# A change to a kernel

A Trainium2 kernel in raw Bass for eight cores. Each change is traced through the code before it is run; then its result is given, and at the end why.

## The inputs

The reference program's inputs, by name, type and shape, before any split over the cores:

~~~text
L0_attn_x: float32 [8, 4096, 1024]
L0_attn_W_in: float32 [1024, 1024]
L0_attn_W_alpha: float32 [1024, 1024]
L0_attn_b_alpha: float32 [1024]
L0_attn_W_beta: float32 [1024, 1024]
L0_attn_b_beta: float32 [1024]
L0_attn_W_v: float32 [1024, 1024]
L0_attn_b_v: float32 [1024]
L0_attn_W_out: float32 [1024, 1024]
L0_ffn_gamma1: float32 [1024]
L0_ffn_Wq: float32 [1024, 1024]
L0_ffn_bq: float32 [1024]
L0_ffn_Wdown: float32 [1024, 64]
L0_ffn_bdown: float32 [64]
L0_ffn_Wup: float32 [64, 2048]
L0_ffn_bup: float32 [2048]
L0_ffn_Wo: float32 [1024, 1024]
L0_ffn_bo: float32 [1024]
L0_ffn_gamma2: float32 [1024]
L0_ffn_Wg: float32 [1024, 8]
L0_ffn_bg: float32 [8]
L0_ffn_We: float32 [8, 1024, 1024]
~~~

## The kernel

This version passes the check below. Parts that the changes do not touch are left out, as marked.

~~~python
import contextlib
import numpy as np
import concourse.bass as bass
import concourse.mybir as mybir
from concourse.alu_op_type import AluOpType as OP
from concourse.bass_utils import run_bass_kernel_spmd
F32 = mybir.dt.float32
BF16 = mybir.dt.bfloat16
AF = mybir.ActivationFunctionType
AX = mybir.AxisListType.X
D = 1024
NCH = 8
TT = 512
NB = 4
# ... lines 15 to 20 left out
W0 = 2
NM = 3
NE = 3
NPL = 64
NEV = 18
LA = 5
def n_plain(tau):
    return NPL if tau < W0 else 16 if tau == NT - 1 else 0
# ... lines 29 to 36 left out
def plain_base(tau):
    return sum(n_plain(q) for q in range(tau))
# ... lines 39 to 63 left out
def n_wo(t):
    return npieces(t - 1) - n_abv(t) - n_t2(t) - 2 - sum(n_s0(t)) - sum(a + b for a, b in n_att(t)) - n_end(t)
def split_unit(n):
    tau = 0
# ... lines 68 to 76 left out
    return tau, NEU + 4 * pr + (F_T2, F_T1, F_T4, F_T3)[i - 1], (i - 1, F_PAIRS.index(pr))
# ... lines 78 to 84 left out
def form_unit(g, which):
    tau = g // 2
    return ubase(tau) + 4 * PAIRS[tau].index(F_PAIRS[g]) + POS[which]
def form_halves(g, form):
    return 8 * g + 2 * F_ORDER.index(form) + 2
# ... lines 90 to 115 left out
def prep_of(tau, op, sl):
    every = [p for q in range(npieces(tau)) for p in preps(tau, q)]
    return prep_base(tau) + every.index((op, sl)) + 1
# ... lines 119 to 124 left out
def build_program():
# ... lines 126 to 131 left out
    xin = dram_in("x", [T, D])
    xout = nc.dram_tensor("out", [T, D], F32, kind="ExternalOutput").ap()
# ... lines 134 to 139 left out
    bo_d = dram_in("bo", [128, D])
    bgb_d = dram_in("bgb", [128, 32])
    idb_d = dram_in("idb", [128, 128], BF16)
# ... lines 143 to 152 left out
    tm = sb("tm", [128, 4096], BF16)
    F1 = sb("F1", [128, 4096], BF16)
# ... lines 155 to 159 left out
    X = sb("X", [128, 8192], BF16)
    Y = sb("Y", [128, 8192], BF16)
# ... lines 162 to 173 left out
    bob = sb("bob", [128, D], F32)
    bgb = sb("bgbs", [128, 32], F32)
    idb = sb("idbs", [128, 128], BF16)
# ... lines 177 to 186 left out
    xT = X[:, 0:4096]
    Xf = X[:, :].bitcast(F32)
    tm1 = Y[:, 4096:8192]
# ... lines 190 to 208 left out
    bk = [ctx.enter_context(nc.psum_tensor(f"bank{i}", [128, 512], F32)) for i in range(8)]
    bkb = [b[:, :].bitcast(BF16) for b in bk]
    s_c1, s_c2, s_bo = sem("s_const1"), sem("s_const2"), sem("s_bo")
    s_sw = sem("s_smallw")
    s_xb = [sem(f"s_xb{i}") for i in range(NB)]
# ... lines 214 to 219 left out
    s_xq = [sem(f"s_xq{i}") for i in range(NB)]
# ... lines 221 to 229 left out
    a_z, a_q, a_vv, a_p, a_o = sem("a_z"), sem("a_q"), sem("a_vv"), sem("a_p"), sem("a_o")
    a_r3, a_h2, a_ge, a_l1, a_l1a = sem("a_r3"), sem("a_h2"), sem("a_ge"), sem("a_l1"), sem("a_l1a")
    v_set, v_t1, v_sc, v_g, v_x1 = sem("v_set"), sem("v_t1"), sem("v_sc"), sem("v_g"), sem("v_x1")
    v_st2, v_nm2, v_t2, v_k, v_vd = sem("v_st2"), sem("v_nm2"), sem("v_t2"), sem("v_k"), sem("v_vd")
    v_mx, v_rs, v_ptv, v_o, v_u = sem("v_mx"), sem("v_rs"), sem("v_ptv"), sem("v_o"), sem("v_u")
    v_nb3, v_t3, v_gm, v_gt = sem("v_nb3"), sem("v_t3"), sem("v_gm"), sem("v_gt")
    v_st1, v_nm1, v_ev, v_xu = sem("v_st1"), sem("v_nm1"), sem("v_ev"), sem("v_xu")
    v_pr, v_gtc, v_ec = sem("v_pr"), sem("v_gtc"), sem("v_ec")
    p_gt, s_gw, s_gb, a_u = sem("p_gt"), sem("s_gw"), sem("s_gb"), sem("a_u")
    g_set, g_pn, v_fm = sem("g_set"), sem("g_pn"), sem("v_fm")
    s_t1, s_t2, s_wd, g_wd = sem("s_t1"), sem("s_t2"), sem("s_wd"), sem("g_wd")
# ... lines 241 to 243 left out
    def orow(t, j, hl, r):
        oT = tm if t == 0 else F1
# ... lines 246 to 253 left out
    def gt_bank(t):
        return bkb[7 if t < NT - 1 else 3]
    def wbank(t, mc):
        return bk[(4 + mc % 2, 6 + mc % 2, (6, 7, 4, 5)[mc % 4])[min(t, 2)]]
    def t3bank(t, p):
        return bkb[(4, 5, 7, 2)[p] if t == 0 else p]
    def sp_prog(sync):
        sync.dma_start(out=cpf[:, :], in_=cpf_d).then_inc(s_c1, 16)
        sync.dma_start(out=cph[:, :], in_=cph_d).then_inc(s_c1, 16)
        sync.dma_start(out=idb[:, :], in_=idb_d).then_inc(s_c1, 16)
        for b in range(NB):
            sync.dma_start(out=xs[0][:, b * D:(b + 1) * D],
# ... lines 266 to 276 left out
                sync.wait_ge(s_cv[u], 16)
            sync.dma_start(out=wm[idx % NM][:, :],
                           in_=wscr[u * 128:(u + 1) * 128, :]).then_inc(s_wm[idx % NM], 16)
        def load_e(idx):
            if idx >= ubase(NT):
                return
            tau, u, form = split_unit(idx)
            if idx == 0:
                sync.wait_ge(p_wout, 16)
                sync.wait_ge(s_cv[8], 16)
            elif idx < NE:
                sync.wait_ge(c_cm, 2 * NMU)
            if idx < NEU:
                sync.wait_ge(s_ce[u], 16)
            if form is not None and tau == W0:
                sync.wait_ge(s_fo[form[0]], 16 * form[1] + 16)
            if idx >= NE and halves_before_reload(idx - NE):
                sync.wait_ge(v_fm, halves_before_reload(idx - NE))
            u += NMU
            sync.dma_start(out=we[idx % NE][:, :],
                           in_=wscr[u * 128:(u + 1) * 128, :]).then_inc(s_we[idx % NE], 16)
        def load_x(t):
            sl = t % 2
            if t >= 2:
                sync.wait_ge(s_o[sl], 64 * (t // 2))
            sync.dma_start(out=xs[sl][:, :].rearrange("p (b f) -> p b f", f=D),
                           in_=xin[t * TT:(t + 1) * TT, :].rearrange("(b p) f -> p b f", p=128)
                           ).then_inc(s_x[sl], 16)
        def load_xl(t, b):
            if b >= 2:
                sync.wait_ge(a_l1a, t * 4 + b - 1)
            sync.dma_start(out=xst[b % 2], in_=xin[t * TT + b * 128:t * TT + (b + 1) * 128, :]
                           ).then_inc(s_xl[b % 2], 16)
        def xt_out(t):
            for b in range(NB):
                sync.wait_ge(a_l1a, t * 4 + b + 1)
                sync.dma_start(out=xT.rearrange("p (k n) -> p k n", n=TT)[:, :, b * 128:(b + 1) * 128],
                               in_=tm[:, b * D:(b + 1) * D], transpose=True).then_inc(s_t1, 16)
        done = [0]
        def store(tau, b):
            sync.dma_start(out=xout[tau * TT + b * 128:tau * TT + (b + 1) * 128, :],
                           in_=xs[tau % 2][:, b * D:(b + 1) * D]).then_inc(s_o[tau % 2], 16)
        def ec(t, n):
            tau = t - 1
            for _ in range(n):
                p = done[0]
                done[0] += 1
                k = p - pbase(tau)
                if k % 4 == 3 if k < n_plain(tau) else k % 2 == 1:
# ... lines 326 to 334 stand in the diff
                    store(tau, 2)
                    store(tau, 3)
                if k == npieces(tau) - 1:
                    for tb in range(2):
                        sync.wait_ge(v_ev, ev_count(tau, 6, tb))
                        store(tau, tb)
        sync.wait_ge(s_xb[2], 16)
        load_x(1)
        sync.wait_ge(c_cm, 20)
        for u in range(12):
            wb(u)
        for u in range(2, 6):
            sync.wait_ge(s_cv[u], 16)
        sync.wait_ge(p_abv, 24 + 16)
        sync.dma_start(out=qt[64:72, :], in_=qm_d).then_inc(s_c2, 16)
        sync.dma_start(out=kt[64:72, :], in_=km_d).then_inc(s_c2, 16)
        sync.dma_start(out=bgb[:, :], in_=bgb_d).then_inc(s_c2, 16)
        sync.wait_ge(g_wd, 1)
        sync.dma_start(out=bob[:, :], in_=bo_d).then_inc(s_bo, 16)
        wb(12)
        wb(13)
        for i in range(NE):
            load_e(i)
        for t in range(1, NT):
            m0 = t * NMU
            if t >= 2:
                for i in range(6):
                    sync.wait_ge(p_abv, t * 24 + 4 * i + 4)
                    load_m(m0 + 5 + i)
                ec(t, n_abv(t))
                for b in range(NB):
                    sync.wait_ge(a_h, t * 4 + b + 1)
                    sync.dma_start(out=F2[:, :].rearrange("p (k n) -> p k n", n=TT)[:, :, b * 128:(b + 1) * 128],
                                   in_=tm[:, b * D:(b + 1) * D], transpose=True).then_inc(s_t2, 16)
                load_m(m0 + 11)
                load_m(m0 + 12)
                ec(t, 2)
                if t + 1 < NT:
                    load_xl(t + 1, 0)
                    load_xl(t + 1, 1)
                ec(t, n_t2(t) - 2)
            else:
                sync.wait_ge(v_xu, 4)
                load_xl(2, 0)
                load_xl(2, 1)
            ec(t, 1)
            sync.wait_ge(p_wq, t * 8 + 4)
            load_m(m0 + 13)
            ec(t, 1)
            sync.wait_ge(p_wq, t * 8 + 8)
            load_m(m0 + 14)
            ec(t, sum(n_s0(t)))
            for j in range(16):
                ec(t, sum(n_att(t)[j]))
                if t + 1 < NT:
                    if j in (3, 6):
                        load_xl(t + 1, 1 + j // 3)
                    if j == 14 and t > W0:
# ... lines 393 to 405 stand in the diff
                load_m(m0 + 17)
                sync.wait_ge(p_win, t * 8 + 8 + 8)
                load_m(m0 + 18)
                if t + 1 > W0 and t + 2 < NT:
                    if t == W0:
                        sync.wait_ge(s_fo[F_T2], 64)
                    for b in range(NB):
                        sync.dma_start(out=Xf[:, b * D:(b + 1) * D],
                                       in_=xin[(t + 2) * TT + b * 128:(t + 2) * TT + (b + 1) * 128, :]
                                       ).then_inc(s_xq[b], 16)
            ec(t, n_end(t))
        ec(NT, npieces(NT - 1))
        sync.wait_ge(s_o[0], 64 * 4)
        sync.wait_ge(s_o[1], 64 * 4)
    def pool_prog(gp):
        g1b = cpf[:, C_G1:C_G1 + 8].rearrange("p (k o) -> p k o", o=1).broadcast_to((128, 8, 128))
        def ld(h):
            u, hf = h // 2, h % 2
            gp.dma_start(out=stgh[h % 4],
                         in_=wall_d[u * 128:(u + 1) * 128, hf * 2048:(hf + 1) * 2048]).then_inc(s_ld[h % 4], 16)
        def cm(u):
            for hf in range(2):
                h = 2 * u + hf
                gp.wait_ge(s_ld[h % 4], 16 * (h // 4 + 1))
                wh = w0s[u][:, hf * 2048:(hf + 1) * 2048]
                if u in (10, 11):
                    for m in range(2):
                        o = gp.tensor_tensor(wh[:, m * 1024:(m + 1) * 1024].rearrange("p (k n) -> p k n", n=128),
                                             stgh[h % 4][:, m * 1024:(m + 1) * 1024]
                                             .rearrange("p (k n) -> p k n", n=128), g1b, OP.mult)
                    o.then_inc(c_cm, 1)
                else:
                    gp.tensor_copy(wh, stgh[h % 4]).then_inc(c_cm, 1)
                gp.wait_ge(c_cm, h + 1)
                if h + 4 < 2 * NMU:
                    ld(h + 4)
        def ce(n):
            e = plain_unit(0, n)
            u = NMU + e
            gp.dma_start(out=wscr[u * 128:(u + 1) * 128, :],
                         in_=wall_d[u * 128:(u + 1) * 128, :]).then_inc(s_ce[e], 16)
        def fstore(g):
            for form in F_ORDER:
                u = NMU + NEU + 4 * F_PAIRS[g] + form
                gp.wait_ge(v_fm, form_halves(g, form))
                gp.dma_start(out=wscr[u * 128:(u + 1) * 128, :],
                             in_=fbuf[form][:, :]).then_inc(s_fo[form], 16)
        def pnorm(t, j):
# ... lines 454 to 527 left out
    def pe_prog(pe):
        done = [0]
        def ec_plain(tau, k):
# ... lines 531 to 537 left out
            if k >= n_banks(tau) or tau == 1:
                pe.wait_ge(v_ec, plain_base(tau) + k - n_banks(tau) + 1)
# ... lines 540 to 544 left out
                               start=(kc == 0), stop=(kc == NCH - 1))
            mm.then_inc(p_ec, 1)
        def ec_block(tau, k):
            ui = unit_of(tau, k)
            i, sl = block_of(tau, k)
            pr, tb = sl // 2, sl % 2
            new = pr == first_pair(tau)
            if i == 0 and new:
                pe.wait_ge(v_gtc, tau - W0 + 1)
                if n_plain(tau):
                    pe.wait_ge(v_ec, plain_base(tau) + 13 + tb)
            if tb == 0:
                pe.wait_ge(s_we[ui % NE], 16 * (ui // NE + 1))
            if new and i == 1:
                pe.wait_ge(a_u, 2 * (tau - W0) + tb + 1)
            elif new and i > 1:
                pe.wait_ge(v_ev, free_count(tau, i - 1, tb))
            if i != 2:
                pe.wait_ge(v_pr, prep_count(tau, k))
            hs = Y if i in IN_Y else X
            for kc in range(NCH):
                mm = pe.matmul(bk[6 + tb][:, :], hs[:, sl * 1024 + kc * 128:sl * 1024 + (kc + 1) * 128],
                               we[ui % NE][:, kc * 512:(kc + 1) * 512],
                               start=(new and kc == 0), stop=(pr == 3 and kc == NCH - 1))
            mm.then_inc(p_ec, 1)
        def ec(t, n):
            tau = t - 1
            for _ in range(n):
                k = done[0] - pbase(tau)
                (ec_plain if k < n_plain(tau) else ec_block)(tau, k)
                done[0] += 1
        def pieces_out(tau):
            if tau < W0:
                pe.wait_ge(v_ec, plain_base(tau + 1))
            else:
                pe.wait_ge(v_ev, NEV * (tau - W0 + 1))
        def gate_t(tau):
            pe.wait_ge(v_gt, tau + 1)
            for b in range(NB):
                mm = pe.transpose(gt_bank(tau)[0:12, b * 128:(b + 1) * 128], gat[:, b * 12:(b + 1) * 12], idb[:, :])
            mm.then_inc(p_gt, 1)
        def wait_m(t, u):
            idx = t * NMU + u
            if t < 2:
                pe.wait_ge(c_cm, 2 * u + 2)
                return w0s[u]
            pe.wait_ge(s_wm[idx % NM], 16 * len(range(idx, 2 * NMU - 1, -NM)))
            return wm[idx % NM]
        def t1(t, parts):
            for p in parts:
                if p == 0:
# ... lines 596 to 607 stand in the diff
            for mc in range(NCH):
                if mc % 4 == 0:
# ... lines 610 to 617 stand in the diff
                for kc in range(NCH):
                    if t == 1 and mc == 0 and kc == 0:
                        pe.wait_ge(v_t1, 8)
                    if t == 0 and mc == 0 and kc % 2 == 0:
                        pe.wait_ge(v_t1, kc // 2 + 1)
                    mm = pe.matmul(wbank(t, mc)[:, :],
                                   w[:, (mc % 4) * 1024 + kc * 128:(mc % 4) * 1024 + (kc + 1) * 128],
                                   xin_t[:, kc * 512:(kc + 1) * 512],
                                   start=(kc == 0), stop=(kc == NCH - 1))
                mm.then_inc(p_win, 1)
                if t >= 2 and mc == 5:
                    t3(t - 1)
        def abv(t):
            for ci in range(24):
                mc, j = ci // 3, ci % 3
                if ci % 4 == 0:
                    w = wait_m(t, 2 + ci // 4)
                if t < 2 and ci == 0:
                    pe.wait_ge(a_xp, t * 8 + 8)
                if t >= 2 and ci < 4:
                    pe.wait_ge(v_t3, (t - 1) * 8 + 2 * ci + 2)
                if t == 1 and ci in (0, 3):
                    pe.wait_ge(v_x1, 7 if ci == 0 else 8)
                if mc >= 2:
                    pe.wait_ge(a_abv, t * 24 + ci - 5)
                for kc in range(NCH):
                    if t >= 2 and ci == 0:
                        pe.wait_ge(a_xp, t * 8 + kc + 1)
                    mm = pe.matmul(bk[(mc % 2) * 3 + j][:, :],
                                   w[:, (ci % 4) * 1024 + kc * 128:(ci % 4) * 1024 + (kc + 1) * 128],
                                   (F2 if t < 2 else tm)[:, kc * 512:(kc + 1) * 512],
                                   start=(kc == 0), stop=(kc == NCH - 1))
                mm.then_inc(p_abv, 1)
                if t >= 2 and ci == 1:
                    gate(t - 1)
                if t - 1 >= W0:
                    if ci == 6:
                        gate_t(t - 1)
                if t == 0:
                    if ci == 8:
                        t1(1, (0, 1))
                    if ci == 14:
                        t1(1, (2, 3))
                if t == 1:
                    if ci == 14:
                        t2(0, (0, 1))
                    if ci == 20:
                        t2(0, (2, 3))
                    if ci == 23:
                        wdn(0)
        def wout(t, u):
# ... lines 669 to 680 left out
            for kc in range(NCH):
                mm = pe.matmul(b[:, :], F1[:, kc * 512 + tb * 128:kc * 512 + (tb + 1) * 128],
# ... lines 683 to 685 left out
        def t2(t, parts):
            h = F1 if t == 1 else tm
            for p in parts:
                if p == 0:
                    pe.wait_ge(a_h, t * 4 + 4)
                    if t == 1:
                        pe.wait_ge(v_o, 16)
                        pe.wait_ge(a_o, 16)
                if t == 0:
                    bb = bkb[6 + p % 2]
                    if p >= 2:
                        pe.wait_ge(v_t2, 2 * p - 2)
                else:
                    bb = bkb[(4, 5, 0, 1)[p]]
                for q in range(2):
                    for b in range(NB):
                        kc = 2 * p + q
                        mm = pe.transpose(bb[:, q * 512 + b * 128:q * 512 + (b + 1) * 128],
                                          h[:, b * D + kc * 128:b * D + (kc + 1) * 128], idb[:, :])
                mm.then_inc(p_t2, 1)
        def wdn(t):
            hT = tm1 if t == 0 else F2
# ... lines 708 to 721 left out
        def wq(t):
            hT = tm1 if t == 0 else F2
            if t == 0:
                pe.wait_ge(a_abv, 48 - 3)
            for mc in range(NCH + 1):
# ... lines 727 to 762 left out
                if t >= 1 and mc in (2, 5):
                    ec(t, 1)
# ... lines 765 to 778 left out
        def pv(t, j):
            pe.wait_ge(v_ptv, t * 16 + j + 1)
            if j >= 2:
                pe.wait_ge(v_o, t * 16 + j - 1)
                pe.wait_ge(a_o, t * 16 + j - 1)
            bo = bk[4 + j % 2]
            for g in range(4):
                mm = pe.matmul(bo[:, g * 128:(g + 1) * 128],
                               ptv[j % 2][:, 512 + (g // 2) * 128:512 + (g // 2 + 1) * 128],
                               ptv[j % 2][:, g * 128:(g + 1) * 128], start=True, stop=True)
            mm.then_inc(p_o, 1)
        def att(t):
            if t >= 1:
                ec(t, n_s0(t)[0])
            score(t, 0)
            if t >= 1:
                ec(t, n_s0(t)[1])
            score(t, 1)
            if t >= 1:
                ec(t, n_s0(t)[2])
            for j in range(16):
                if j + 2 < 16:
                    score(t, j + 2)
                if t >= 1:
                    ec(t, n_att(t)[j][0])
                if j >= 1:
                    pv(t, j - 1)
                if j == 0:
                    pe.wait_ge(a_vv, t * 8 + 8)
                    pe.wait_ge(v_vd, t * 8 + 8)
                if j >= 2:
                    pe.wait_ge(v_ptv, t * 16 + j - 1)
                pe.wait_ge(g_pn, t * 16 + j + 1)
                bb = bkb[2 + j % 2]
                for p in range(2):
                    pe.transpose(bb[:, 512 + p * 128:512 + (p + 1) * 128],
                                 vt[:, (2 * j + p) * 128:(2 * j + p + 1) * 128], idb[:, :])
                for g in range(4):
                    mm = pe.transpose(bb[:, g * 128:(g + 1) * 128],
                                      pb[j % 3][:, g * 128:(g + 1) * 128], idb[:, :])
                mm.then_inc(p_ptv, 1)
                if t >= 1:
                    ec(t, n_att(t)[j][1])
                elif j < 8:
                    wout(1, j)
            pv(t, 15)
        def wo(t):
            oT = tm if t == 0 else F1
            w0 = wait_m(t, 12)
            w1 = wait_m(t, 13)
            for u in range(8):
                tb, half = u // 2, u % 2
                if u == 0:
                    pe.wait_ge(v_o, t * 16 + 16)
                    pe.wait_ge(a_o, t * 16 + 16)
                if t == 0 and u in (2, 3):
                    pe.wait_ge(v_t2, 10 + 2 * u)
                if u >= 4:
                    pe.wait_ge(v_u, t * 8 + u - 3)
                for kc in range(NCH):
                    mm = pe.matmul(bk[(u + 2) % 4][:, :],
                                   oT[:, kc * 512 + tb * 128:kc * 512 + (tb + 1) * 128],
                                   (w1 if half else w0)[:, kc * 512:(kc + 1) * 512],
                                   start=(kc == 0), stop=(kc == NCH - 1))
                mm.then_inc(p_wo, 1)
        def t3(t):
            for p in range(4):
                if p == 0:
                    pe.wait_ge(a_h2, t * 4 + 4)
                bb = t3bank(t, p)
                h2 = F1 if t == 0 else F2
                for q in range(2):
                    for b in range(NB):
                        kc = 2 * p + q
                        mm = pe.transpose(bb[:, q * 512 + b * 128:q * 512 + (b + 1) * 128],
                                          h2[:, b * D + kc * 128:b * D + (kc + 1) * 128], idb[:, :])
                mm.then_inc(p_t3, 1)
        def gate(t):
            pe.wait_ge(v_t3, t * 8 + 8)
            for b in range(NB):
                for kc in range(NCH):
                    mm = pe.matmul(gate_bank(t)[:, b * 8:(b + 1) * 8],
                                   h2T[:, kc * 512 + b * 128:kc * 512 + (b + 1) * 128],
                                   wgb[:, kc * 8:(kc + 1) * 8],
                                   start=(kc == 0), stop=(kc == NCH - 1))
            mm.then_inc(p_gate, 1)
        pe.wait_ge(s_c1, 48)
        t1(0, range(4))
        win(0)
        abv(0)
        win(1)
        for u in range(8):
            wout(0, u)
        abv(1)
        wq(0)
        att(0)
        t2(1, range(4))
        wo(0)
        wdn(1)
        for t in range(1, NT):
            if t >= 2:
                abv(t)
                ec(t, n_abv(t))
                for u in range(8):
                    wout(t, u)
                ec(t, n_t2(t))
# ... lines 885 to 891 stand in the diff
        ec(NT - 1, n_end(NT - 1))
        t3(NT - 1)
        ec(NT, 2)
        gate(NT - 1)
        ec(NT, 2)
        gate_t(NT - 1)
        ec(NT, npieces(NT - 1) - 4)
    def act_prog(s):
        def load_set(i):
            s.add_instruction(mybir.InstLoadActFuncSet(
                name=nc.get_next_instruction_name(), act_func_set_id=i, ins=[], outs=[]))
        def ln1_rstd(t):
            s.wait_ge(v_st1, t + 1 if t < 2 else t + 7)
            s.activation(out=sml[:, L1:L1 + 4],
                         in_=st1[:, :].rearrange("p (b k) -> p k b", k=2)[:, 1, :],
                         func=AF.Ln, bias=cpf[:, C_E1:C_E1 + 1])
            s.drain()
            s.activation(out=sml[:, R1:R1 + 4], in_=sml[:, L1:L1 + 4], func=AF.Exp,
                         scale=-0.5).then_inc(a_l1, 1)
        def ln1_app(t, b):
            if b == 0:
                s.wait_ge(v_nm1, t + 1)
                if t == 1:
                    s.wait_ge(p_t1, 4)
            s.activation(out=tm1[:, b * D:(b + 1) * D], in_=xs[t][:, b * D:(b + 1) * D],
                         func=AF.Identity, scale=sml[:, R1 + b:R1 + b + 1],
                         bias=sml[:, N1 + b:N1 + b + 1]).then_inc(a_l1a, 1)
        def ln1b_rstd(t, b):
            s.wait_ge(v_st1, 4 * t - 6 + b + 1)
            s.activation(out=sml[:, L1 + b:L1 + b + 1], in_=st1[:, 2 * b + 1:2 * b + 2],
                         func=AF.Ln, bias=cpf[:, C_E1:C_E1 + 1])
            s.drain()
            s.activation(out=sml[:, R1 + b:R1 + b + 1], in_=sml[:, L1 + b:L1 + b + 1], func=AF.Exp,
                         scale=-0.5).then_inc(a_l1, 1)
        def ln1b_app(t, b):
            s.wait_ge(v_nm1, 4 * t - 6 + b + 1 if t <= W0 + 1 else t + 7)
            if t > 2 and b == 0:
                s.wait_ge(s_t2, 64 * (t - 2))
            s.activation(out=tm[:, b * D:(b + 1) * D], in_=xst[b % 2],
                         func=AF.Identity, scale=sml[:, R1 + b:R1 + b + 1],
                         bias=sml[:, N1 + b:N1 + b + 1]).then_inc(a_l1a, 1)
        def win(t, mcs=range(NCH)):
            for mc in mcs:
                s.wait_ge(p_win, t * 8 + mc + 1)
                s.activation(out=(F2 if t < 2 else tm)[:, mc * 512:(mc + 1) * 512], in_=wbank(t, mc)[:, :],
                             func=AF.Silu).then_inc(a_xp, 1)
                if t == 0 and mc == 4:
                    load_set(SET_LNE)
# ... lines 940 to 987 left out
        def ln2_app(t, b):
# ... lines 989 to 993 left out
            s.activation(out=(F1 if t == 1 else tm)[:, b * D:(b + 1) * D], in_=xs[t % 2][:, b * D:(b + 1) * D],
                         func=AF.Identity, scale=sml[:, r2 + 4 + b:r2 + 5 + b],
                         bias=sml[:, n2 + 4 + b:n2 + 5 + b]).then_inc(a_h, 1)
        def ln2b(t, b):
# ... lines 998 to 1009 left out
            s.activation(out=tm[:, b * D:(b + 1) * D], in_=xs[t % 2][:, b * D:(b + 1) * D],
# ... lines 1011 to 1046 left out
        def oev(t, j):
# ... lines 1048 to 1050 left out
            o.then_inc(a_o, 1)
# ... lines 1052 to 1078 left out
        def ln3_first():
            n2 = N2[0]
            for b in range(NB + 1):
                if b < NB:
                    s.wait_ge(v_u, 2 * b + 2)
                    s.activation(out=GB[:, 0:D], in_=ub[:, b * D:(b + 1) * D], func=AF.Square,
                                 bias=sml[:, n2 + b:n2 + b + 1], accum_out=sml[:, SS + b:SS + b + 1])
                    s.drain()
                    s.activation(out=sml[:, L3 + b:L3 + b + 1], in_=sml[:, SS + b:SS + b + 1], func=AF.Ln,
                                 scale=1.0 / D, bias=cpf[:, C_E2:C_E2 + 1])
# ... lines 1089 to 1091 left out
                if b >= 1:
                    s.wait_ge(v_nb3, b)
                    s.activation(out=F1[:, (b - 1) * D:b * D], in_=ub[:, (b - 1) * D:b * D], func=AF.Identity,
                                 scale=sml[:, RU + b - 1:RU + b],
                                 bias=sml[:, NB3 + b - 1:NB3 + b]).then_inc(a_h2, 1)
        def ln3_rstd(t, b):
            n2 = N2[t % 2]
            s.wait_ge(v_u, t * 8 + 2 * b + 2)
            s.activation(out=F2[:, b * D:(b + 1) * D], in_=ub[:, b * D:(b + 1) * D], func=AF.Square,
                         bias=sml[:, n2 + b:n2 + b + 1], accum_out=sml[:, SS + b:SS + b + 1])
            s.drain()
            s.activation(out=sml[:, L3 + b:L3 + b + 1], in_=sml[:, SS + b:SS + b + 1], func=AF.Ln,
                         scale=1.0 / D, bias=cpf[:, C_E2:C_E2 + 1])
# ... lines 1105 to 1107 left out
        def ln3_app(t, b):
            s.wait_ge(v_nb3, t * 4 + b + 1)
            s.activation(out=F2[:, b * D:(b + 1) * D], in_=ub[:, b * D:(b + 1) * D], func=AF.Identity,
                         scale=sml[:, RU + b:RU + b + 1],
                         bias=sml[:, NB3 + b:NB3 + b + 1]).then_inc(a_h2, 1)
        def ln3(t):
            for b in range(NB):
# ... lines 1115 to 1127 left out
        def gate(t):
            s.wait_ge(v_gm, t + 1)
            for b in range(NB):
# ... lines 1131 to 1136 left out
        for b in range(NB):
# ... lines 1138 to 1145 left out
        for b in range(NB):
# ... lines 1147 to 1154 left out
        for t in range(1, NT):
            if t >= 2:
# ... lines 1157 to 1162 left out
                for b in range(NB):
# ... lines 1164 to 1174 left out
    def dve_prog(v):
# ... lines 1176 to 1182 left out
        def slot(buf, sl):
            return buf[:, sl * D:(sl + 1) * D]
# ... lines 1185 to 1206 left out
                    v.wait_ge(p_ec, pos(tau, 3, sl) + 1)
                    o = v.tensor_tensor(xk, xk, yk, OP.subtract)
                elif op == "A12":
                    v.wait_ge(p_ec, pos(tau, 4, sl) + 1)
                    o = v.tensor_tensor(xk3, rows(0, tb), gcol(G_O + pr * 512, tb), OP.mult)
                else:
                    v.wait_ge(p_ec, pos(tau, 1, sl) + 1)
                    v.wait_ge(v_pr, prep_of(tau, "A12", sl))
                    o = v.tensor_tensor(yk, xk, yk, OP.subtract)
                o.then_inc(v_pr, 1)
        def prep0(tau, ks):
            if ks[0] == 0:
                if tau == W0:
                    for form in range(4):
                        v.wait_ge(s_fo[form], 64)
                if tau + 1 < NT:
                    v.wait_ge(p_win, (tau + 1) * 8 + 8)
            for k in ks:
                prep(tau, k)
        formed = [0]
        def unit(g, which, c):
            n = form_unit(g, which)
            v.wait_ge(s_we[n % NE], 16 * (n // NE + 1))
            return we[n % NE][:, c * 2048:(c + 1) * 2048]
        def fm(n):
            for _ in range(n):
                g, i, c = formed[0] // 8, formed[0] % 8 // 2, formed[0] % 2
                formed[0] += 1
                form = F_ORDER[i]
                t1h, t2h, out = (fbuf[f][:, c * 2048:(c + 1) * 2048] for f in (F_T1, F_T2, form))
                if g == 0 and i == 0:
                    v.wait_ge(p_wq, 16)
                    v.wait_ge(s_cv[10], 16)
                elif g >= 1:
                    v.wait_ge(s_fo[form], 16 * g)
                if form == F_T1:
                    o = v.tensor_tensor(out, unit(g, 1, c), unit(g, 0, c), OP.subtract)
                elif form == F_T3:
                    o = v.tensor_tensor(out, unit(g, 3, c), unit(g, 1, c), OP.subtract)
                elif form == F_T2:
                    v.wait_ge(v_fm, form_halves(g, F_T1))
                    o = v.tensor_tensor(out, unit(g, 3, c), t1h, OP.subtract)
                else:
                    v.wait_ge(v_fm, form_halves(g, F_T2))
                    o = v.tensor_tensor(out, unit(g, 2, c), t2h, OP.subtract)
                o.then_inc(v_fm, 1)
        def ec_form(t, n, at):
            for q in range(n):
# ... lines 1255 to 1260 stand in the diff
            e, half = u // 2, u % 2
            dst = xs[tau % 2][:, tb * D + half * 512:tb * D + (half + 1) * 512]
            v.wait_ge(p_ec, p + 1)
            v.scalar_tensor_tensor(dst, plain_bank(tau, k)[:, :], gatf[:, tb * 8 + e:tb * 8 + e + 1], dst,
                                   OP.mult, OP.add).then_inc(v_ec, 1)
        def ec(t, n):
            if t == 0:
                return
            tau = t - 1
            for _ in range(n):
                k = done[0] - pbase(tau)
                done[0] += 1
                more = tau >= W0 and k + LA < npieces(tau)
                if k < n_plain(tau):
                    ec_plain(tau, k)
                    if more:
                        prep(tau, k + LA)
                    continue
                i, sl = block_of(tau, k)
                if more and (sl < 6 or i == 0):
                    prep(tau, k + LA)
                if sl >= 6:
                    tb = sl % 2
                    bank = bk[6 + tb][:, :]
                    c4 = xs[tau % 2][:, :].rearrange("p (h b f) -> p h b f", h=2, f=D)[:, :, tb]
                    v.wait_ge(p_ec, pbase(tau) + k + 1)
                    if i >= 2:
                        v.wait_ge(v_ev, ev_count(tau, i - 1, tb))
                    if i == 0:
                        v.wait_ge(a_u, 2 * (tau - W0) + tb + 1)
                        add(c4[:, 0, 0:512], U[tb][:, :])
                    elif i == 1:
                        v.tensor_tensor(U[tb][:, :], bank, U[tb][:, :], OP.add).then_inc(v_ev, 1)
                        v.wait_ge(v_ev, free_count(tau, 1, tb))
                        add(c4[:, 1].rearrange("p (n f) -> p n f", f=512), twice(U[tb][:, :]))
                        add(c4[:, 0, 512:D], U[tb][:, :])
                    elif i == 2:
                        add(c4[:, :, 512:D], twice(bank))
                    elif i == 4:
                        add(c4[:, 1].rearrange("p (n f) -> p n f", f=512), twice(bank))
                    else:
                        add({3: c4[:, 1, 0:512], 5: c4[:, 0, 0:512], 6: c4[:, 0, 512:D]}[i], bank)
                    if more and i >= 1:
                        prep(tau, k + LA)
        def twice(a):
            return a.rearrange("p (o n) -> p o n", o=1).broadcast_to((128, 2, 512))
        def add(dst, src):
            v.tensor_tensor(dst, src, dst, OP.add).then_inc(v_ev, 1)
        def gate_copy(tau):
            v.wait_ge(p_gt, tau - W0 + 1)
            v.tensor_copy(gtr, gt_bank(tau)[0:12, 0:512]).then_inc(v_gtc, 1)
        def ln1_bn(t, u):
            x0 = xs[t]
            if t == 0:
                if u % 2 == 0:
                    v.wait_ge(s_xb[u // 2], 16)
            elif u == 0:
                v.wait_ge(s_x[1], 16)
            v.bn_stats(bst1[:, u * 6:(u + 1) * 6], x0[:, u * 512:(u + 1) * 512])
        def ln1q_bn(t, b):
            v.wait_ge(s_xq[b], 16 * (t - W0 - 1))
            for u in (2 * b, 2 * b + 1):
                v.bn_stats(bst1[:, u * 6:(u + 1) * 6], Xf[:, u * 512:(u + 1) * 512])
        def ln1b_bn(t, b):
            v.wait_ge(s_xl[b % 2], 16 * (2 * (t - 2) + b // 2 + 1))
            for u in (2 * b, 2 * b + 1):
                v.bn_stats(bst1[:, u * 6:(u + 1) * 6], xst[b % 2][:, (u % 2) * 512:(u % 2 + 1) * 512])
        def ln1b_aggr(t, b):
            v.drain()
            v.bn_aggr(st1[:, 2 * b:2 * b + 2], bst1[:, b * 12:(b + 1) * 12]).then_inc(v_st1, 1)
        def ln1b_nm(t, b):
            v.wait_ge(a_l1, 4 * t - 6 + b + 1)
            v.scalar_tensor_tensor(sml[:, N1 + b:N1 + b + 1], st1[:, 2 * b:2 * b + 1], -1.0,
                                   sml[:, R1 + b:R1 + b + 1], OP.mult, OP.mult).then_inc(v_nm1, 1)
        def ln1_aggr(t):
            v.drain()
            for b in range(NB):
                r = v.bn_aggr(st1[:, 2 * b:2 * b + 2], bst1[:, b * 12:(b + 1) * 12])
            r.then_inc(v_st1, 1)
        def ln1_nm(t):
            v.wait_ge(a_l1, t + 1 if t < 2 else t + 7)
            v.scalar_tensor_tensor(sml[:, N1:N1 + 4],
                                   st1[:, :].rearrange("p (b k) -> p k b", k=2)[:, 0, :], -1.0,
                                   sml[:, R1:R1 + 4], OP.mult, OP.mult).then_inc(v_nm1, 1)
# ... lines 1345 to 1352 stand in the diff
                            OP.mult).then_inc(v_g, 1)
        def abv(t):
            for mc in range(NCH):
                v.wait_ge(a_abv, t * 24 + mc * 3 + 1)
                v.tensor_scalar(ta[mc % 2], ta[mc % 2], 0.5, 0.5, OP.mult, OP.add)
                v.wait_ge(a_abv, t * 24 + mc * 3 + 3)
                v.scalar_tensor_tensor(tb_[mc % 2], tb_[mc % 2], 1.0, tv[mc % 2], OP.add, OP.mult)
                v.drain()
                v.tensor_tensor_scan(hb[mc % 2], ta[mc % 2], tb_[mc % 2], hcar[:, mc:mc + 1],
                                     OP.mult, OP.add).then_inc(v_sc, 1)
                if mc >= 1:
                    gmul(t, mc - 1)
                if t == 0 and mc in (2, 4):
                    t1(1, range(mc - 2, mc))
                if t == 1 and mc in (4, 6):
                    t2(0, range(2 * mc - 8, 2 * mc - 4))
                if t >= 2 and mc == 0:
                    gates(t - 1)
                if t == W0 and 1 <= mc <= 6:
                    fm(1)
                if t > W0 and t + 1 < NT:
                    if 1 <= mc <= NB:
                        ln1q_bn(t + 1, mc - 1)
                    if mc == NB + 1:
                        ln1_aggr(t + 1)
                if t - 1 >= W0:
                    if mc == 1:
                        gate_copy(t - 1)
                    if mc in (4, 5, 6):
                        prep0(t - 1, ((0, 1), (2, 3), (4,))[mc - 4])
        def x1ev(t, u):
            x1 = xs[t % 2]
            sl = slice(u * 512, (u + 1) * 512)
            if t >= 2 and u == 0:
                v.wait_ge(s_x[t % 2], 16 * ((t + 1) // 2))
            v.wait_ge(p_wout, t * 8 + u + 1)
            v.scalar_tensor_tensor(x1[:, sl], bk[6 + u % 2 if t == 1 else u % 4][:, :], 0.5, x1[:, sl],
                                   OP.mult, OP.add).then_inc(v_x1, 1)
            v.drain()
            v.bn_stats(bst[:, u * 6:(u + 1) * 6], x1[:, sl])
        def ln2_aggr(t):
            v.drain()
            for b in range(NB):
                r = v.bn_aggr(st2[:, 2 * b:2 * b + 2], bst[:, b * 12:(b + 1) * 12])
            r.then_inc(v_st2, 1)
        def ln2b_aggr(t, b):
            v.drain()
            v.bn_aggr(st2[:, 2 * b:2 * b + 2], bst[:, b * 12:(b + 1) * 12]).then_inc(v_st2, 1)
        def ln2b_nm(t, b):
# ... lines 1402 to 1416 left out
        def t2(t, kcs):
            hT = tm1 if t == 0 else F2
            for kc in kcs:
                if kc % 2 == 0:
                    v.wait_ge(p_t2, t * 4 + kc // 2 + 1)
                bb = bkb[(6, 7, 6, 7)[kc // 2] if t == 0 else (4, 5, 0, 1)[kc // 2]]
                v.tensor_copy(hT[:, kc * 512:(kc + 1) * 512],
                              bb[:, (kc % 2) * 512:(kc % 2 + 1) * 512]).then_inc(v_t2, 1)
        def kv(t):
            for hd in range(16):
# ... lines 1427 to 1446 left out
                if hd in (5, 11):
                    ec(t, 1)
# ... lines 1449 to 1459 left out
        def oev(t, j):
# ... lines 1461 to 1463 left out
            o.then_inc(v_o, 1)
        def att(t):
            ec(t, n_s0(t)[0])
            smax(t, 0)
            ec(t, n_s0(t)[1])
            smax(t, 1)
            rsum(t, 0)
            ec(t, n_s0(t)[2])
            for j in range(16):
# ... lines 1473 to 1476 left out
                ec(t, n_att(t)[j][0])
# ... lines 1478 to 1480 left out
                v.tensor_copy(ptv[j % 2][:, :], bkb[2 + j % 2][:, 0:768]).then_inc(v_ptv, 1)
# ... lines 1482 to 1502 left out
                ec(t, n_att(t)[j][1])
# ... lines 1504 to 1518 left out
        def xu(t, bs=range(NB)):
            x1, n2 = xs[t % 2], N2[t % 2]
            for b in bs:
                sl = slice(b * D, (b + 1) * D)
# ... lines 1523 to 1529 left out
        def t3(t):
            for kc in range(NCH):
# ... lines 1532 to 1535 left out
                bb = t3bank(t, kc // 2)
                v.tensor_scalar_mul(h2T[:, kc * 512:(kc + 1) * 512],
                                    bb[:, (kc % 2) * 512:(kc % 2 + 1) * 512],
# ... lines 1539 to 1570 left out
        t1(0, range(4))
# ... lines 1572 to 1593 left out
        xu(0, range(2, NB))
        gates(0)
        for t in range(1, NT):
            if t >= 2:
# ... lines 1598 to 1600 left out
                ec(t, n_abv(t))
                for b in range(NB):
# ... lines 1603 to 1608 left out
                ec(t, early)
# ... lines 1610 to 1612 left out
                else:
                    ec(t, n_t2(t) - early)
            kv(t)
            att(t)
            if t <= W0:
                ec_form(t, n_wo(t), ((0, 1, 3, 4, 7, 8, 11, 12, 15, 16, 18, 19, 22, 23), (0, 1, 2, 3, 6, 7))[t - 1])
            else:
                ec(t, n_wo(t))
# ... lines 1621 to 1623 left out
            xu(t, range(2, NB))
            if t < NT - 1:
                t3(t)
        ec(NT - 1, n_end(NT - 1))
# ... lines 1628 to 1631 left out
        ec(NT, 4)
        gate_copy(NT - 1)
        ec(NT, npieces(NT - 1) - 4)
# ... lines 1635 to 1641 left out
def kernel(**inputs):
# ... lines 1643 to 1684 left out
    base = {
# ... lines 1686 to 1692 left out
        "bo": np.ascontiguousarray(np.broadcast_to(arr("L0_ffn_bo").reshape(1, D), (128, D))),
        "bgb": np.ascontiguousarray(np.broadcast_to(np.tile(arr("L0_ffn_bg"), 4), (128, 32))),
        "idb": np.eye(128, dtype=ml_dtypes.bfloat16),
# ... lines 1696 to 1707 left out
~~~

## The check

Each version is built for the chip and then run in the instruction-level simulator with its race detector on. The run must end, and the outputs must be finite and agree with the reference within bounds. A version can fail by a data race, a semaphore race, a deadlock, NaN or inf, wrong values, a read of memory that it has not written, or a refusal by the build. The simulator fills memory that was never written with NaN and refuses most reads of bytes that still belong to an earlier tile.

## Change 1, to the kernel above

~~~diff
--- before.py
+++ after.py
@@ -326,9 +326,6 @@
                     sync.wait_ge(p_ec, p + 1)
                     load_e(unit_of(tau, k) + NE)
                 if tau < W0:
-                    if k >= NPL - 4:
-                        sync.wait_ge(v_ec, p + 1)
-                        store(tau, k % 4)
                     continue
                 if p == pos(tau, 5, 4):
                     sync.wait_ge(v_ev, ev_count(tau, 4, 1))
@@ -393,13 +390,17 @@
                         sync.wait_ge(p_ec, pos(t - 1, 5, 7) + 1)
                         sync.wait_ge(v_pr, prep_base(t))
                         xt_out(t + 1)
-            if t <= W0:
+            if t == W0:
                 xt_out(t + 1)
             ec(t, n_wo(t))
             sync.wait_ge(p_wo, t * 8 + 7)
             load_m(m0 + 15)
             sync.wait_ge(p_wo, t * 8 + 8)
             load_m(m0 + 16)
+            if t <= W0:
+                for b in range(NB):
+                    sync.wait_ge(v_ec, plain_base(t - 1) + NPL - 3 + b)
+                    store(t - 1, b)
             if t + 1 < NT:
                 load_x(t + 1)
                 sync.wait_ge(p_win, t * 8 + 8 + 4)
@@ -596,12 +597,12 @@
                     pe.wait_ge(a_l1a, t * 4 + 4)
                 if t == 1 and p >= 2:
                     pe.wait_ge(v_t1, 3 + p)
-                bb = bkb[6 + p % 2 if t == 1 else p]
+                bb = bkb[(p, 6 + p % 2, (4, 5, 0, 1)[p])[t]]
                 for q in range(2):
                     for b in range(NB):
                         kc = 2 * p + q
                         mm = pe.transpose(bb[:, q * 512 + b * 128:q * 512 + (b + 1) * 128],
-                                          tm1[:, b * D + kc * 128:b * D + (kc + 1) * 128], idb[:, :])
+                                          (tm if t == 2 else tm1)[:, b * D + kc * 128:b * D + (kc + 1) * 128], idb[:, :])
                 mm.then_inc(p_t1, 1)
         def win(t):
             xin_t = (F1, tm, X)[min(t, 2)]
@@ -610,8 +611,10 @@
                     w = wait_m(t, mc // 4)
                 if t < 2 and mc >= 2:
                     pe.wait_ge(a_xp, t * 8 + mc - 1)
-                if t >= 2 and mc == 0:
-                    pe.wait_ge(s_t1, 64 * (t - 1))
+                if t == 2 and mc == 0:
+                    pe.wait_ge(v_t1, 12)
+                if t >= 3 and mc == 0:
+                    pe.wait_ge(s_t1, 64 * (t - 2))
                     pieces_out(t - 2)
                 if t >= 2 and mc >= 4:
                     pe.wait_ge(a_xp, t * 8 + mc - 3)
@@ -885,7 +888,12 @@
                 wdn(t)
             wq(t)
             att(t)
-            ec(t, n_wo(t))
+            if t == 1:
+                ec(t, 1)
+                t1(2, range(4))
+                ec(t, n_wo(t) - 1)
+            else:
+                ec(t, n_wo(t))
             wo(t)
             if t + 1 < NT:
                 win(t + 1)
@@ -1255,6 +1263,8 @@
                 ec(t, 1)
                 if q in at:
                     fm(1)
+                if t == 1 and q % 2 == 1 and q < 8:
+                    t1(2, (q // 2,))
         def ec_plain(tau, k):
             p = pbase(tau) + k
             u, tb = plain_unit(tau, k // 4), k % 4
@@ -1345,8 +1355,8 @@
         def t1(t, parts):
             for p in parts:
                 v.wait_ge(p_t1, t * 4 + p + 1)
-                v.tensor_copy((tm if t == 1 else F1)[:, p * 1024:(p + 1) * 1024],
-                              bkb[6 + p % 2 if t == 1 else p]).then_inc(v_t1, 1)
+                v.tensor_copy((F1, tm, xT)[t][:, p * 1024:(p + 1) * 1024],
+                              bkb[(p, 6 + p % 2, (4, 5, 0, 1)[p])[t]]).then_inc(v_t1, 1)
         def gmul(t, mc):
             v.wait_ge(a_sh, t * 8 + mc + 1)
             v.tensor_tensor(F1[:, mc * 512:(mc + 1) * 512], hb[mc % 2], ta[mc % 2],
~~~

### Trace

1. Hunks in order.
- SP `ec`: the `k >= NPL - 4` block (wait `v_ec`, `store`) is removed for tau < 2.
- SP loop: `xt_out(t + 1)` runs for t == 2 only. Four waits on `v_ec` with `store(t - 1, b)` move to after `load_m(m0 + 16)`, for t = 1 and 2.
- PE `t1`: tile 2 gets banks `(4, 5, 0, 1)[p]` and source `tm`.
- PE `win`: t == 2 waits `v_t1` 12 and loses `pieces_out(0)`; t >= 3 waits `s_t1` at `64 * (t - 2)`.
- PE loop, t == 1: `ec(t, 1)`, `t1(2, range(4))`, `ec(t, n_wo(t) - 1)`, then `wo`.
- DVE `ec_form`: after q = 1, 3, 5, 7 at t == 1 comes `t1(2, (q // 2,))`.
- DVE `t1`: destination `(F1, tm, xT)[t]`, with the matching banks.

2. Stores. Before, k = 60..63 waited for `v_ec >= p + 1`, which is 61..64 for tau 0 and 125..128 for tau 1. Now `plain_base(t - 1) + NPL - 3 + b` gives 0 + 61 + b and 64 + 61 + b, the same numbers with the same block b. Are all four stores ahead of the load that needs them? `load_x(2)` waits `s_o[0]` at 64, four stores of 16, and the stores are now directly above it. `load_x(3)` likewise takes `s_o[1]` at 64. SP first waits `p_wo` at 16 or 24, and PE does the plain pieces before `wo`, so no cycle arises. Closed.

3. Counts of `s_t1`. `xt_out(2)` is gone. `xt_out(3)` comes from t == 2, and `xt_out(4)` to `xt_out(7)` from `j == 14 and t > W0`. With NT = 8 (the final `s_o` waits are 64 * 4 per slot), the total is 5 * 64 = 320. `win(3)` wants 64 and `win(7)` wants 320. These agree.

4. Counts of `v_t1`. Tiles 0, 1 and 2 add four each, hence 12. `p_t1` for tile 2 goes to 9..12, and DVE waits `t * 4 + p + 1` = 9..12. These agree. For t = 0 and 1 the tuples return p and `6 + p % 2`, destinations F1 and tm, as before.

5. Data and operands. One bf16 view of a bank has 1024 columns: q = 0, 1 and four blocks of 128 fill it. DVE copies it to `xT[:, p * 1024:...]`, and `win(2)` reads `X[:, kc * 512:...]` for kc 0..7, the same 4096 columns. PE reads SBUF and writes PSUM, and VectorE reads PSUM and writes SBUF; both are legal. `tm` is written by `ln1b_app(2, b)`, ended by `a_l1a`, and `t1` waits `t * 4 + 4` = 12. ACT overwrites `tm` in `win(2)` only after `p_win`, which PE raises after the transposes. The earlier tenants of X are in lines left out; the removed DMA wrote the same columns at about this point, but whether DVE has the orderings SP had cannot be settled from the printed lines.

6. Is there a cycle between PE and DVE? PE issues piece q0, four transpose groups with no wait on `v_t1`, then pieces 1 onward. DVE does q0, then q1, then copies p = 0. Piece 3 needs an earlier `v_ec`, which DVE reaches without further PE help, since all `p_t1` increments come before piece 1. The `at` tuple reaches 23, so q = 7 exists and all four copies run. No deadlock.

7. Does losing `pieces_out(0)` expose bank 6 or 7 in `win(2)`? `wbank(2, 0)` is bank 6. Before `win(2)`, `wo(1)` at u = 7 waits `v_u >= 12`. The DVE instructions that raise it consume `p_wo` of tile 1, which PE raises only after all of `n_wo(1)`. If they stood ahead of `ec_form` on DVE, PE's `v_ec` waits would never be met, so they follow it. The Trainium skill's PSUM page says that VectorE's queue is strict FIFO, so the plain evacuations precede. Closed.

8. Banks 0 and 1. `wo` u = 2 and 3 write them after `ec(t, n_wo(t) - 1)`, whose late `v_ec` waits lie beyond q = 7 on DVE. Reads of the scores before them come ahead of PE's `g_pn` wait at 32, assuming the score banks are 0 and 1 (those lines are left out). No fault is visible.

9. Banks 4 and 5. The last writers before `t1(2)` are `pv(1, 14)` in `bk[4]` and `pv(1, 15)` in `bk[5]`, from `bo = bk[4 + j % 2]`. Their readers are `oev` on DVE (`v_o`) and `oev` on ACT (`a_o`). `pv(1, 15)` itself waits `v_o` and `a_o` at `16 + 14` = 30, covering j up to 13 only. `oev` 14 and 15 mean counts 31 and 32. Which wait before `t1(2)` demands those?

10. Candidates, in PE order after `pv(t, 15)`:
- `ec(t, 1)`: `v_ec >= k - n_banks(0) + 1`. The wait names a piece already evacuated or due before piece k. PE issues every attention piece before `pv(t, 15)`, and DVE's loop holds them too. It therefore asks for nothing after `oev(15)` on DVE in the natural order, and it counts nothing that ACT does.
- `a_l1a >= 12`: this is `ln1b_app(2, 3)`. Its input is loaded at SP's j = 6 (`1 + j // 3` = 3), so it can precede the end of attention. Where it stands on ACT is in lines left out.
- `v_t1`: waited only for `t == 1 and p >= 2`.
- `wo`'s `v_o` and `a_o` at `t * 16 + 16` = 32 come after `t1(2)`.

11. Could the omitted start of `ec_plain` hold such a wait? It serves every plain piece, so it is an unlikely place, but those lines are left out. The printed comparison is `t2(1, range(4))`, also straight after attention, also on banks `(4, 5, 0, 1)`: there PE waits `v_o` 16 and `a_o` 16 explicitly. The new `t1(2)` uses the same banks in the same position without them.

12. What happens then? At p = 1, PE transposes into bank 5 across all 128 partitions, while `oev(1, 15)` on ACT and DVE may still be reading the output of `pv(1, 15)`. At p = 0, bank 4 stands likewise with `oev(1, 14)`. The one piece of eight matmuls in between gives time, not order. The PSUM page of the Trainium skill says that two engines on one bank and quadrant are not arbitrated and that the hardware raises a collision error. A detector that asks for a semaphore path finds none in the printed lines.

13. Weighing. Stores, transpose counts, shapes, bank 6/7 reuse and progress close. The remaining fault is the unordered write of banks 4 and 5 by `t1(2)` after `pv(1, 14)` and `pv(1, 15)`. It is met at tile 1's end, before `win(2)`. It would vanish if hidden ACT and DVE order places `ln1b_app(2, 3)` and its inputs after both last `oev` calls. The forecast is a data race on PSUM.

Verdict before the run: it fails with a data race (chance of passing: 27 in 100).

### Result

The version failed with a data race.

~~~text
PsumBankConflict: PSUM bank conflict (core 0): PE WRITE(bank4) and the earlier DVE READ(bank4) both use PSUM bank 4, partitions 0-31, and nothing orders them: the earlier instruction is DVE instruction #472 and engine PE is only synchronized with DVE instructions through #470.
Prior Instruction I-17561 : DVE TensorCopy out=[dt.bfloat16@F1_set+262592:[[4096, 64], [16, 2], [512, 8], [1, 8]]] in=[dt.float32@bank4_set+64:[[512, 64], [256, 2], [1, 64]]]  update:S[v_o]++1
Current Instruction I-3714 :  PE Matmult out=[dt.bfloat16@bank4_set:[[1024, 128], [1, 128]]] in=[dt.bfloat16@idbs_set:[[128, 128], [1, 128]], dt.bfloat16@tm_set:[[4096, 128], [1, 128]]] start_tensor_calc=True stop_tensor_calc=True is_transpose=True tile_size=(128, 128) tile_position=(0, 0) 
~~~

## Trying a fix

Steps 9 to 12 found it: the PE write of `bank4` from `tm` is `t1(2)` at p = 0; DVE #472, updating `v_o`, is beyond #470. A repair can wait for `v_o` and `a_o` at 32 before the first transpose, covering banks 4 and 5 as `t2(1)` does.

~~~diff
--- before.py
+++ after.py
@@ -596,4 +596,7 @@
                 if p == 0:
                     pe.wait_ge(a_l1a, t * 4 + 4)
+                    if t == 2:
+                        pe.wait_ge(v_o, 32)
+                        pe.wait_ge(a_o, 32)
                 if t == 1 and p >= 2:
                     pe.wait_ge(v_t1, 3 + p)
~~~

Both counts reach 32 from `oev(1, 15)`, whose input `pv(1, 15)` was issued earlier on PE, so the waits should close both attention banks without a cycle. The failing transpose had already passed its `a_l1a` wait, so that wait is satisfiable. The remaining risks are earlier tenants of X and left-out lines that still count `s_t1` by the old schedule. Both are less likely than a pass. Chance of passing: 80 in 100.

The patched version passed the check.

The run confirms that waits for `v_o` and `a_o` at 32 close the conflict, and that the moved stores, the `s_t1` counts and the reuse of X pass the check together; the patched version was not run on a chip. The patch cures the fault. It gives up the overlap of `t1(2)`, and of the PE work behind it, with the last `oev` calls. No further place needed mending.

## Why change 1 failed

The deciding rule is on the PSUM page of the Trainium skill: a TensorE write and a VectorE or ScalarE access to one bank and quadrant are not arbitrated. Overlap raises an error and can corrupt the read, so the result could be wrong on a chip too (not run).

Before the change, tile 1's `wo` waited for 32 on both `v_o` and `a_o` before `win(2)` wrote banks 4 and 5.

The trace in hindsight. The forecast was right. Steps 9 and 10 decided it, and both hold.

Recounted, 320 for `s_t1`, 12 for `v_t1` and `v_u`, and 61 to 64 and 125 to 128 for the stores hold.

Step 12 put bank 5 first; the run stopped at bank 4, which that step also listed.

The result settles step 11's doubt for DVE: neither the hidden start of `ec_plain` nor the `a_l1a` wait carried its last read of bank 4. ACT's order before the patch remains unshown. Steps 5, 6, 7, 8 and 11 leaned partly on left-out lines; the patched version's pass found no fault there.

To carry over. When PE work is placed so that it reuses PSUM banks ahead of the wait that used to cover them, check that some wait before it, direct or through another engine, covers the last read of each bank by every engine. The counts that the last writer waited for do not cover the reads of its own output.
